# A change to a kernel

A Trainium2 kernel in raw Bass. Each change is traced through the code before it is run; then its result is given, and at the end why.

## The inputs

From the reference program:

~~~python
kernel_name = 'mk_conv_preact_d1_conv_nchw64_r2_faa51e'
_drawn_inputs = setup_inputs
def setup_inputs(seed: int=0):
    np.random.seed(seed)
    _w = jnp.asarray
    def _rec_inputs():
        import jax
        import jax.numpy as jnp
        _gk = jax.random.key(seed)
        x = 7.22e-05 + 1 * jax.random.normal(jax.random.fold_in(_gk, 1), (32, 32, 32, 32), jnp.float32)
        return x
    x = _rec_inputs()
    def _L0_conv_setup():
        import jax, jax.numpy as jnp
        import numpy as np
        PS = 8
        E = 8
        def patchify(x, ps):
            B, C, h, w = x.shape
            nv, nh = (h // ps, w // ps)
            xp = jnp.pad(x, ((0, 0), (0, 0), (1, 1), (1, 1)))
            k = ps + 2
            iv = jnp.arange(nv)[:, None] * ps + jnp.arange(k)[None, :]
            ih = jnp.arange(nh)[:, None] * ps + jnp.arange(k)[None, :]
            win = xp[:, :, iv[:, None, :, None], ih[None, :, None, :]]
            return win.reshape(B * nv * nh, C, k, k)
        def unpatchify(y, h, w, ps):
            y = y[:, :, 1:-1, 1:-1]
            nv, nh = (h // ps, w // ps)
            C = y.shape[1]
            p = y.reshape(-1, C, nv * nh, ps * ps)
            B = p.shape[0]
            p = p.transpose(0, 1, 3, 2)
            p = p.reshape(B, C, ps, ps, nv, nh)
            p = p.transpose(0, 1, 4, 2, 5, 3)
            return p.reshape(B, C, h, w)
        key = jax.random.key(seed)
        k1, k2, k3 = jax.random.split(key, 3)
        C = 32
        x = jax.random.normal(k1, (32, C, 32, 32), dtype=jnp.float32)
        Wg = jax.random.normal(k2, (C, E), dtype=jnp.float32) * 0.05
        bg = jnp.zeros((E,), dtype=jnp.float32)
        Wexp = jax.random.normal(k3, (E, C, C, 3, 3), dtype=jnp.float32) * 0.05
        bexp = jnp.zeros((E, C), dtype=jnp.float32)
        return {'x': x, 'Wg': Wg, 'bg': bg, 'Wexp': Wexp, 'bexp': bexp}
    _L0_conv_all = _L0_conv_setup()
    _L0_conv_in = {k: v for k, v in _L0_conv_all.items() if k in ('Wg', 'bg', 'Wexp', 'bexp')}
    del _L0_conv_all
    return {'x': x, 'L0_conv_Wg': _L0_conv_in['Wg'], 'L0_conv_bg': _L0_conv_in['bg'], 'L0_conv_Wexp': _L0_conv_in['Wexp'], 'L0_conv_bexp': _L0_conv_in['bexp']}
def setup_inputs(seed=0):
    import zlib
    import numpy as np
    out = dict(_drawn_inputs(seed))
    spreads = {'L0_conv_bg': (0.0, 0.1), 'L0_conv_bexp': (0.0, 0.8)}
    factors = {}
    for name, (base, spread) in spreads.items():
        noise = np.random.default_rng([zlib.crc32(name.encode()), seed]).standard_normal(out[name].shape)
        drawn = base * np.exp(spread * noise) if base else spread * noise
        out[name] = jnp.asarray(drawn.astype(out[name].dtype))
    for name, factor in factors.items():
        out[name] = (out[name] * factor).astype(out[name].dtype)
    return out
~~~

## The kernel

This version passes the check below.

~~~python
from contextlib import ExitStack
import concourse.bass as bass
from concourse import mybir
B, C, H, W = 32, 32, 32, 32
E, TAPS, PS = 8, 3, 8
NB = 5
NP = NB * NB
KEEP = H // PS
GI, GROUPS = 4, B // 4
GN = GI * NP
PIX = PS * PS
WIN = PS + 2
PITCH = NB * PS + 2
KROWS = PS * WIN
KC = TAPS * C + 1
KP = KC + 1
KW = 128
NW = TAPS * C
WG = C // 16
PARTS = 3
LOT, LOTS = NB, NP // NB
CH = 5
CHUNKS = [(t, min(CH, NW - t)) for t in range(0, NW, CH)]
NCH = len(CHUNKS)
NCB = 4
XB = 4
SQ = 32
HALF = H * W // 2
C_ID, C_BG, C_CODE, C_OWNED, C_OWN, C_SPAN, C_END = 0, 64, 72, 200, 400, 656, 912
ROUTING_AT = ({11: "logits", 14: "select"}, {1: "logits", 5: "select"})
CHUNKS_AT = ((15, 16, 17, 18, 19, 20, 21, 22, 23, 24), (6, 8, 10, 12, 14, 16, 17, 19, 21, 22))
EARLY = 2
PART_LOTS = ((0, EARLY), (EARLY, LOTS))
READS = 2 * GI
LATE_AT = {4: 2, 6: 3, 8: 4}
WARM_UP = (8, 4)
FULL_ROWS = KEEP * PS + 1
def group_order(g):
    has_next, steady = g + 1 < GROUPS, min(g, 1)
    chunks = [("chunk", c) for c in range(NCH)] if has_next else []
    order = []
    for n in range(NP):
        order.append(("conv", n))
        if n in ROUTING_AT[steady] and has_next:
            order.append((ROUTING_AT[steady][n],))
        if n in CHUNKS_AT[steady]:
            order += chunks[:2]
            chunks = chunks[2:]
    return order + chunks
def build(nc, x, gates, weights, consts, ones, out):
    fp32, bf16 = mybir.dt.float32, mybir.dt.bfloat16
    ALU, ACT, AX = mybir.AluOpType, mybir.ActivationFunctionType, mybir.AxisListType
    with ExitStack() as ctx:
        def sb(name, shape, dt=fp32):
            return ctx.enter_context(nc.sbuf_tensor(name, shape, dt))
        def bank(name, banks=1):
            return ctx.enter_context(nc.psum_tensor(name, [128, 512 * banks], fp32))
        def sem(name):
            return ctx.enter_context(nc.semaphore(name))
        XG = [sb(f"XG{u}", [128, GN, KROWS]) for u in range(2)]
        WS = [sb(f"WS{u}", [128, NW, GN]) for u in range(2)]
        XT = [sb(f"XT{i}", [128, H * W]) for i in range(XB)]
        XN = sb("XN", [128, PITCH * PITCH])
        WIND = sb("WIND", [128, NP * WIN * WIN])
        YT = sb("YT", [128, 2, NP * C])
        BLK = sb("BLK", [128, H * W])
        WPF = sb("WPF", [128, NW * KP + KW - KP], bf16)
        CONST = sb("CONST", [128, C_END])
        GATE = sb("GATE", [128, 2 * E * NP])
        STATS = sb("STATS", [128, 12])
        MV = sb("MV", [128, 2])
        VAR, LN, ROOT, RSTD, NEWT = (sb(n, [128, 1]) for n in ("VAR", "LN", "ROOT", "RSTD", "NEWT"))
        SUMS = sb("SUMS", [128, NP])
        ROWS = sb("ROWS", [128, PITCH, NB])
        SHARE = sb("SHARE", [128, 2 * E])
        LOGIT, LMINUS, LEXP, LCODE = (sb(n, [128, E]) for n in ("LOGIT", "LMINUS", "LEXP", "LCODE"))
        LMAX, LSUM, LPICK, PROB = (sb(n, [128, 1]) for n in ("LMAX", "LSUM", "LPICK", "PROB"))
        HOT = sb("HOT", [128, 128], bf16)
        HOTT = sb("HOTT", [128, GN], bf16)
        PTWO = sb("PTWO", [128, 2])
        PBM = [sb(f"PBM{i}", [128, KEEP * W]) for i in range(2)]
        def wide(co, kx):
            at = (co * TAPS + kx) * KP
            return WPF[:, at:at + KW]
        IDB = CONST[:].bitcast(bf16)[:, 2 * C_ID:2 * C_ID + 128]
        BG = CONST[0:GN, C_BG:C_BG + E]
        WROW = WG * TAPS * KP
        spare = XG[1][:].rearrange("p n k -> p (n k)")
        W0 = spare[:, 0:WROW]
        WPART = spare[:, 1024:1024 + PARTS * WROW // 2].bitcast(bf16).rearrange("p (t f) -> p t f", t=PARTS)
        conv_bank = [bank(f"conv_bank{i}") for i in range(NCB)]
        chunk_bank = [bank(f"chunk_bank{i}") for i in range(NCB)]
        windows_dram = [nc.dram_tensor(f"windows{u}", (GI * C * NP, WIN * WIN), fp32).ap() for u in range(2)]
        x_loaded = [sem(f"x_loaded{i}") for i in range(XB)]
        w_loaded, const_loaded, gate_loaded = sem("w_loaded"), sem("const_loaded"), sem("gate_loaded")
        half_loaded = [sem(f"half_loaded{h}") for h in range(2)]
        rest_ready, part_ready, wp_loaded = sem("rest_ready"), sem("part_ready"), sem("wp_loaded")
        wind_zeroed, pads_set, wp_zeroed = sem("wind_zeroed"), sem("pads_set"), sem("wp_zeroed")
        ones_set = [sem(f"ones_set{u}") for u in range(2)]
        chain = sem("chain")
        var_ready, ln_done, root_ready = sem("var_ready"), sem("ln_done"), sem("root_ready")
        normalised = sem("normalised")
        strip_ready, windows_written = sem("strip_ready"), sem("windows_written")
        share_ready = sem("share_ready")
        early_filled, late_filled = sem("early_filled"), sem("late_filled")
        part_loaded = [[sem(f"part_loaded{u}_{part}") for part in range(2)] for u in range(2)]
        logits_done = sem("logits_done")
        centred, exp_done = sem("centred"), sem("exp_done")
        onehot_ready, select_done, select_copied = sem("onehot_ready"), sem("select_done"), sem("select_copied")
        prob_ready, prob_done, prob_copied = sem("prob_ready"), sem("prob_done"), sem("prob_copied")
        chunk_done, chunk_copied, chunk_copied_dve = sem("chunk_done"), sem("chunk_copied"), sem("chunk_copied_dve")
        conv_done, lot_turned = sem("conv_done"), sem("lot_turned")
        out_ready, out_stored = sem("out_ready"), sem("out_stored")
        x_rows = x.rearrange("(g b) c h w -> g (b c) (h w)", b=GI)
        out_rows = out.rearrange("(g b) c h w -> g (b c) (h w)", b=GI)
        def middle_tap(u, lot):
            first, middle, third = (XG[u][ky * C:(ky + 1) * C].rearrange("p (b n) k -> p b n k", b=GI)
                                    [:, :, lot * LOT:(lot + 1) * LOT] for ky in range(TAPS))
            return [(middle[:, :, :, 0:KROWS - WIN], first[:, :, :, WIN:KROWS]),
                    (middle[:, :, :, KROWS - WIN:KROWS], third[:, :, :, KROWS - 2 * WIN:KROWS - WIN])]
        def copied(g, c):
            if g > 0:
                return chunk_copied, NCH // 2 + (g - 1) * NCH + c + 1
            return (chunk_copied_dve if c % 2 else chunk_copied), c // 2 + 1
        def x_arrived(g):
            return x_loaded[g % XB], 32 * (g // XB + (g % XB > 0))
        def writes_done(g):
            return 16 * KEEP * (g + 1)
        def weights_of(g, c):
            t, n = CHUNKS[c]
            return WS[g % 2][0:KC, t:t + n, :], chunk_bank[c % NCB][0:KC, 0:n * GN].rearrange("p (t n) -> p t n", n=GN)
        def window_copies():
            area, row = WIN * WIN, NP * WIN * WIN
            copies = [(bass.AP(WIND, KEEP * area, [[row, 128], [NB * area, KEEP], [WIN, WIN]]),
                       bass.AP(XN, KEEP * PS, [[PITCH * PITCH, 128], [PS * PITCH, KEEP], [PITCH, WIN]])),
                      (bass.AP(WIND, KEEP * NB * area, [[row, 128], [area, NB], [1, WIN]]),
                       bass.AP(XN, KEEP * PS * PITCH, [[PITCH * PITCH, 128], [PS, NB], [1, WIN]]))]
            copies += [(bass.AP(WIND, v * NB * area, [[row, 128], [area, KEEP], [WIN, WIN], [1, WIN]]),
                        bass.AP(XN, v * PS * PITCH, [[PITCH * PITCH, 128], [PS, KEEP], [PITCH, WIN], [1, WIN]]))
                       for v in range(KEEP)]
            return copies
        block = ctx.enter_context(nc.Block())
        @block.sync
        def _(sp):
            def load_x(g):
                for h in range(2):
                    half = slice(h * HALF, (h + 1) * HALF)
                    sp.dma_start(XT[g % XB][:, half], x_rows[g][:, half]
                                 ).then_inc(half_loaded[h] if g == 0 else x_loaded[g % XB], 16)
            def write_strip(g, v):
                u, last = g % 2, NP if v == KEEP - 1 else (v + 1) * NB
                if g > 1 and v == 0:
                    for part in range(2):
                        sp.wait_ge(part_loaded[u][part], 16 * READS * (g // 2))
                sp.wait_ge(strip_ready, g * KEEP + v + 1)
                sp.dma_start(windows_dram[u].rearrange("(p k) w -> p k w", k=NP)[:, v * NB:last, :],
                             WIND[:, v * NB * WIN * WIN:last * WIN * WIN].rearrange("p (k w) -> p k w", w=WIN * WIN)
                             ).then_inc(windows_written, 16)
            def write_windows(g):
                for v in range(KEEP):
                    write_strip(g, v)
            def read_patches(g):
                u = g % 2
                sp.wait_ge(windows_written, writes_done(g))
                for part, (lo, hi) in enumerate(PART_LOTS):
                    if g > 1:
                        sp.wait_ge(conv_done, LOTS * (g - 2) + hi)
                    for b in range(GI):
                        some = slice(b * NP + lo * LOT, b * NP + hi * LOT)
                        for ky in (0, 2):
                            sp.dma_start(XG[u][ky * C:(ky + 1) * C, some],
                                         windows_dram[u].rearrange("(n j) w -> j n w", j=C)
                                         [:, some, ky * WIN:ky * WIN + KROWS]
                                         ).then_inc(part_loaded[u][part], 16)
            def stores(g):
                for q in range(2):
                    sp.wait_ge(out_ready, g * 2 + q + 1)
                    sp.dma_start(out_rows[g][:, q * HALF:(q + 1) * HALF],
                                 XT[g % XB][:, q * HALF:(q + 1) * HALF]).then_inc(out_stored, 16)
            def spread(part):
                sp.wait_ge(part_ready, part + 1)
                if part == 0:
                    sp.wait_ge(wp_zeroed, 1)
                sp.dma_start(WPF[part * E:(part + 1) * E, 0:NW * KP],
                             WPART[:, part, :]).then_inc(wp_loaded, 16)
            def set_ones(u):
                sp.dma_start(XG[u][TAPS * C:KC].rearrange("p n k -> p (n k)"), ones).then_inc(ones_set[u], 16)
            load_x(0)
            set_ones(0)
            spread(0)
            load_x(1)
            spread(1)
            write_strip(0, 0)
            spread(2)
            for v in range(1, KEEP):
                write_strip(0, v)
            read_patches(0)
            load_x(2)
            write_windows(1)
            sp.wait_ge(wp_loaded, 16 * PARTS)
            set_ones(1)
            read_patches(1)
            load_x(3)
            for g in range(GROUPS):
                if g > 0:
                    stores(g - 1)
                if g > 0 and g + XB - 1 < GROUPS:
                    sp.wait_ge(out_stored, 32 * g)
                    load_x(g + XB - 1)
                if g + 2 < GROUPS:
                    write_windows(g + 2)
                    read_patches(g + 2)
            stores(GROUPS - 1)
            sp.wait_ge(out_stored, 32 * GROUPS)
        @block.gpsimd
        def _(pool):
            nc.gpsimd.memset(WPF[:].bitcast(fp32), 0.0).then_inc(wp_zeroed, 1)
            area = WIN * WIN
            edges = (bass.AP(WIND, KEEP * area, [[NP * area, 128], [NB * area, KEEP], [1, area]]),
                     WIND[:, KEEP * NB * area:NP * area])
            for part in range(PARTS - 1):
                pool.wait_ge(part_ready, part + 1)
                if part == 1:
                    pool.wait_ge(normalised, 1)
                nc.gpsimd.tensor_tensor(W0, W0, WPART[:, part, :], ALU.subtract).then_inc(rest_ready, 1)
                if part == 0:
                    for edge in edges:
                        nc.gpsimd.memset(edge, 0.0).then_inc(wind_zeroed, 1)
            pool.wait_ge(rest_ready, PARTS - 1)
            nc.gpsimd.tensor_copy(WPART[:, PARTS - 1, :], W0).then_inc(part_ready, 1)
        @block.vector
        def _(dve):
            steps = [0]
            def then_next(ins):
                steps[0] += 1
                ins.then_inc(chain, 1)
                dve.wait_ge(chain, steps[0])
            def statistics(g):
                if g > 0:
                    dve.wait_ge(*x_arrived(g))
                for h in range(2):
                    if g == 0:
                        dve.wait_ge(half_loaded[h], 16)
                    last = nc.vector.bn_stats(STATS[:, 6 * h:6 * h + 6], XT[g % XB][:, HALF * h:HALF * (h + 1)])
                then_next(last)
                then_next(nc.vector.bn_aggr(MV[:], STATS[:]))
                nc.vector.tensor_scalar(VAR[:], MV[:, 1:2], 1e-5, None, ALU.add).then_inc(var_ready, 1)
            def deviation(g):
                dve.wait_ge(root_ready, g + 1)
                then_next(nc.vector.scalar_tensor_tensor(NEWT[:], ROOT[:], ROOT[:], VAR[:], ALU.mult, ALU.mult))
                then_next(nc.vector.tensor_scalar(NEWT[:], NEWT[:], -0.5, 1.5, ALU.mult, ALU.add))
                then_next(nc.vector.tensor_tensor(RSTD[:], ROOT[:], NEWT[:], ALU.mult))
            def normalise(g):
                if g > 0:
                    dve.wait_ge(strip_ready, KEEP * g)
                inside = bass.AP(XN, PITCH + 1, [[PITCH * PITCH, 128], [PITCH, H], [1, W]])
                nc.vector.tensor_scalar(inside, XT[g % XB][:].rearrange("p (h w) -> p h w", w=W),
                                        MV[:, 0:1], RSTD[:],
                                        ALU.subtract, ALU.mult).then_inc(normalised, 1)
                dve.wait_ge(normalised, g + 1)
            def windows(g):
                dve.wait_ge(windows_written, writes_done(g - 1))
                copies = window_copies()
                for to, source in copies[:2]:
                    nc.vector.tensor_copy(to, source)
                for to, source in copies[2:]:
                    nc.vector.tensor_copy(to, source).then_inc(strip_ready, 1)
            def sums(g):
                then_next(nc.vector.tensor_reduce(
                    ROWS[:, 0:FULL_ROWS, :],
                    bass.AP(XN, 0, [[PITCH * PITCH, 128], [PITCH, FULL_ROWS], [PS, NB], [1, WIN]]), AX.X, ALU.add))
                then_next(nc.vector.tensor_reduce(
                    SUMS[:].rearrange("p (v h) -> p v h", v=NB),
                    bass.AP(ROWS, 0, [[PITCH * NB, 128], [PS * NB, NB], [1, NB], [NB, WIN]]), AX.X, ALU.add))
                product = BLK[:, 0:2 * E * NP].rearrange("p (e k) -> p e k", k=NP)
                then_next(nc.vector.tensor_tensor(product, bass.AP(SUMS, 0, [[NP, 128], [0, 2 * E], [1, NP]]),
                                                  GATE[:].rearrange("p (e k) -> p e k", k=NP), ALU.mult))
                nc.vector.tensor_reduce(SHARE[:], product, AX.X, ALU.add).then_inc(share_ready, 1)
            def routing(g):
                dve.wait_ge(logits_done, g + 1)
                then_next(nc.vector.scalar_tensor_tensor(LOGIT[0:GN], chunk_bank[0][0:GN, 0:E],
                                                         1.0 / (WIN * WIN), BG, ALU.mult, ALU.add))
                then_next(nc.vector.tensor_reduce(LMAX[0:GN], LOGIT[0:GN], AX.X, ALU.max))
                nc.vector.tensor_scalar(LMINUS[0:GN], LOGIT[0:GN], LMAX[0:GN], None,
                                        ALU.subtract).then_inc(centred, 1)
                dve.wait_ge(centred, g + 1)
                then_next(nc.vector.scalar_tensor_tensor(LCODE[0:GN], LMINUS[0:GN], 0.0,
                                                         CONST[0:GN, C_CODE:C_CODE + E], ALU.is_ge, ALU.mult))
                then_next(nc.vector.tensor_reduce(LPICK[0:GN], LCODE[0:GN], AX.X, ALU.min))
                nc.vector.tensor_scalar(HOT[0:GN], CONST[0:GN, C_CODE:C_CODE + 128], LPICK[0:GN], None, ALU.is_equal).then_inc(onehot_ready, 1)
                dve.wait_ge(exp_done, g + 1)
                nc.vector.reciprocal(PROB[0:GN], LSUM[0:GN]).then_inc(prob_ready, 1)
            def selection(g):
                dve.wait_ge(select_done, g + 1)
                nc.vector.tensor_copy(HOTT[:], chunk_bank[1][:, 0:GN]).then_inc(select_copied, 1)
            def probabilities(g):
                dve.wait_ge(prob_done, g + 1)
                nc.vector.tensor_copy(PTWO[:], chunk_bank[3][:, 0:2]).then_inc(prob_copied, 1)
            def prob_map(g):
                dve.wait_ge(prob_copied, g + 1)
                span = [CONST[:, C_SPAN + KEEP * W * i:C_SPAN + KEEP * W * (i + 1)] for i in range(2)]
                then_next(nc.vector.tensor_scalar(PBM[g % 2][:], span[0], PTWO[:, 0:1], None, ALU.mult))
                then_next(nc.vector.scalar_tensor_tensor(PBM[g % 2][:], span[1], PTWO[:, 1:2], PBM[g % 2][:],
                                                         ALU.mult, ALU.add))
            def early_lots(g):
                u = g % 2
                dve.wait_ge(part_loaded[u][0], 16 * READS * (g // 2 + 1))
                for lot in range(EARLY):
                    for to, source in middle_tap(u, lot):
                        last = nc.vector.tensor_copy(to, source)
                    last.then_inc(early_filled, 1)
            def turn_lot(g, lot):
                at = g * LOTS + lot
                dve.wait_ge(conv_done, at + 1)
                to = bass.AP(YT, lot * LOT * C, [[2 * NP * C, 128], [C, LOT], [NP * C, 2], [1, C]])
                nc.vector.transpose(to, conv_bank[at % NCB][:, 0:LOT * PIX].rearrange("p (n s q) -> p n s q", s=2, q=SQ)
                                    ).then_inc(lot_turned, 1)
            def finish(g):
                dve.wait_ge(lot_turned, (g + 1) * LOTS)
                blocks = bass.AP(YT, 0, [[2 * NP * C, 128], [NB, KEEP], [1, KEEP], [NP * C, 2], [NP, C]])
                then_next(nc.vector.transpose(
                    bass.AP(BLK, 0, [[H * W, 128], [PS * W, KEEP], [PS, KEEP], [W, PS], [1, PS]]), blocks))
                for v in range(KEEP):
                    prob = bass.AP(PBM[g % 2], v * W, [[KEEP * W, 128], [0, PS], [1, W]])
                    strip = BLK[:, v * PS * W:(v + 1) * PS * W].rearrange("p (i h) -> p i h", i=PS)
                    last = nc.vector.scalar_tensor_tensor(strip, strip, 0.0, prob, ALU.max, ALU.mult)
                then_next(last)
                for q in range(2):
                    rows = XT[g % XB][:, q * HALF:(q + 1) * HALF]
                    nc.vector.tensor_tensor(rows, BLK[:, q * HALF:(q + 1) * HALF], rows, ALU.add).then_inc(out_ready, 1)
            def first_chunk(c):
                dve.wait_ge(chunk_done, c + 1)
                to, source = weights_of(0, c)
                nc.vector.tensor_copy(to, source).then_inc(chunk_copied_dve, 1)
            for region in (XN[:], HOT[:], ROWS[:]):
                nc.vector.memset(region, 0.0).then_inc(pads_set, 1)
            statistics(0)
            deviation(0)
            dve.wait_ge(pads_set, 3)
            normalise(0)
            dve.wait_ge(gate_loaded, 16)
            sums(0)
            statistics(1)
            dve.wait_ge(const_loaded, 16)
            routing(0)
            selection(0)
            for c in range(1, NCH, 2):
                first_chunk(c)
            early_lots(0)
            probabilities(0)
            prob_map(0)
            deviation(1)
            normalise(1)
            sums(1)
            windows(1)
            for g in range(GROUPS):
                if g + 1 < GROUPS:
                    routing(g + 1)
                if g + 2 < GROUPS:
                    statistics(g + 2)
                if g + 1 < GROUPS:
                    selection(g + 1)
                    probabilities(g + 1)
                if g > 0:
                    finish(g - 1)
                if g + 1 < GROUPS:
                    prob_map(g + 1)
                turn_lot(g, 0)
                if g + 2 < GROUPS:
                    deviation(g + 2)
                    normalise(g + 2)
                    windows(g + 2)
                turn_lot(g, 1)
                if g + 2 < GROUPS:
                    sums(g + 2)
                turn_lot(g, 2)
                turn_lot(g, 3)
                if g + 1 < GROUPS:
                    early_lots(g + 1)
                turn_lot(g, 4)
            finish(GROUPS - 1)
        @block.scalar
        def _(act):
            def root(g):
                act.wait_ge(var_ready, g + 1)
                nc.scalar.activation(LN[:], VAR[:], ACT.Ln).then_inc(ln_done, 1)
                act.wait_ge(ln_done, g + 1)
                nc.scalar.activation(ROOT[:], LN[:], ACT.Exp, scale=-0.5).then_inc(root_ready, 1)
            def exponent(g):
                act.wait_ge(centred, g + 1)
                nc.scalar.activation(LEXP[0:GN], LMINUS[0:GN], ACT.Exp, accum_out=LSUM[0:GN]).then_inc(exp_done, 1)
            def chunk(g, c):
                act.wait_ge(chunk_done, g * NCH + c + 1)
                to, source = weights_of(g, c)
                nc.scalar.copy(to, source).then_inc(chunk_copied, 1)
            def late_lot(g, lot):
                act.wait_ge(part_loaded[g % 2][1], 16 * READS * (g // 2 + 1))
                for to, source in middle_tap(g % 2, lot):
                    last = nc.scalar.copy(to, source)
                last.then_inc(late_filled, 1)
            act.dma_start(W0, weights).then_inc(w_loaded, 16)
            nc.scalar.preload_act_table_set("natural_log_exp_and_others")
            act.dma_start(CONST[:], consts).then_inc(const_loaded, 16)
            act.dma_start(GATE[:], gates).then_inc(gate_loaded, 16)
            act.wait_ge(w_loaded, 16)
            nc.scalar.copy(WPART[:, 0, :], W0).then_inc(part_ready, 1)
            root(0)
            act.wait_ge(rest_ready, 1)
            nc.scalar.copy(WPART[:, 1, :], W0).then_inc(part_ready, 1)
            act.wait_ge(wind_zeroed, 2)
            act.wait_ge(normalised, 1)
            copies = window_copies()
            for to, source in copies[:2]:
                nc.scalar.copy(to, source)
            for to, source in copies[2:]:
                nc.scalar.copy(to, source).then_inc(strip_ready, 1)
            root(1)
            exponent(0)
            for c in range(0, NCH, 2):
                chunk(0, c)
            for g in range(GROUPS):
                for step in group_order(g):
                    if step[0] == "logits":
                        exponent(g + 1)
                        if g + 2 < GROUPS:
                            root(g + 2)
                    elif step[0] == "conv" and step[1] in LATE_AT:
                        late_lot(g, LATE_AT[step[1]])
                    elif step[0] == "chunk":
                        chunk(g + 1, step[1])
        @block.tensor
        def _(pe):
            def logits(g):
                pe.wait_ge(share_ready, g + 1)
                for i in range(2):
                    last = nc.tensor.matmul(chunk_bank[0][0:GN, 0:E],
                                            CONST[:, C_OWNED + GN * i:C_OWNED + GN * (i + 1)],
                                            SHARE[:, E * i:E * (i + 1)], start=i == 0, stop=i == 1)
                last.then_inc(logits_done, 1)
            def select(g):
                pe.wait_ge(onehot_ready, g + 1)
                nc.tensor.matmul(chunk_bank[1][:, 0:GN], HOT[0:GN, :], IDB[0:GN, 0:GN],
                                 start=True, stop=True).then_inc(select_done, 1)
            def probabilities(g):
                pe.wait_ge(prob_ready, g + 1)
                if g > 0:
                    pe.wait_ge(prob_copied, g)
                for i in range(2):
                    last = nc.tensor.matmul(chunk_bank[3][:, i:i + 1],
                                            CONST[0:GN, C_OWN + 128 * i:C_OWN + 128 * (i + 1)],
                                            PROB[0:GN], start=True, stop=True)
                last.then_inc(prob_done, 1)
            def chunk(g, c):
                t, n = CHUNKS[c]
                if c == 0:
                    pe.wait_ge(select_copied, g + 1)
                if c == 3 and g > 0:
                    pe.wait_ge(prob_copied, g + 1)
                if c >= NCB:
                    pe.wait_ge(*copied(g, c - NCB))
                for j in range(n):
                    kx, co = divmod(t + j, C)
                    last = nc.tensor.matmul(chunk_bank[c % NCB][:, j * GN:(j + 1) * GN],
                                            wide(co, kx), HOTT[:], start=True, stop=True)
                last.then_inc(chunk_done, 1)
            def conv(g, n):
                at = g * LOTS + n // LOT
                for kx in range(TAPS):
                    for b in range(GI):
                        patch = b * NP + n
                        o = conv_bank[at % NCB][b * C:(b + 1) * C, n % LOT * PIX:(n % LOT + 1) * PIX]
                        taps = bass.AP(XG[g % 2], patch * KROWS + kx, [[GN * KROWS, KC], [WIN, PS], [1, PS]])
                        last = nc.tensor.matmul(o, WS[g % 2][0:KC, kx * C:(kx + 1) * C, patch], taps,
                                                start=kx == 0, stop=kx == TAPS - 1)
                return last
            def warm_up(times):
                wide = CONST[:].bitcast(bf16)
                for _ in range(times):
                    nc.tensor.matmul(conv_bank[NCB - 1][:], wide[:, 0:128], wide[:, 0:512], start=True, stop=True)
            pe.wait_ge(const_loaded, 16)
            pe.wait_ge(normalised, 1)
            warm_up(WARM_UP[0])
            logits(0)
            warm_up(WARM_UP[1])
            select(0)
            pe.wait_ge(wp_loaded, 16 * PARTS)
            for c in range(NCH):
                chunk(0, c)
            for g in range(GROUPS):
                for c in (NCH - 2, NCH - 1):
                    pe.wait_ge(*copied(g, c))
                if g == 0:
                    probabilities(0)
                if g < 2:
                    pe.wait_ge(ones_set[g], 16)
                for step in group_order(g):
                    if step[0] == "conv":
                        n = step[1]
                        at = g * LOTS + n // LOT
                        if n % LOT == 0 and n < EARLY * LOT:
                            pe.wait_ge(early_filled, g * EARLY + n // LOT + 1)
                        if n % LOT == 0 and n >= EARLY * LOT:
                            pe.wait_ge(late_filled, g * (LOTS - EARLY) + (n // LOT - EARLY + 1))
                        if n % LOT == 0 and at >= NCB:
                            pe.wait_ge(lot_turned, at - NCB + 1)
                        last = conv(g, n)
                        if n % LOT == LOT - 1:
                            last.then_inc(conv_done, 1)
                    elif step[0] == "logits":
                        logits(g + 1)
                    elif step[0] == "select":
                        select(g + 1)
                        probabilities(g + 1)
                    else:
                        chunk(g + 1, step[1])
def constants(bg):
    import numpy as np
    c = np.zeros((128, C_END), np.float32)
    one = np.float32(1.0).view(np.uint32) >> 16
    c[:, C_ID:C_ID + 64] = (np.eye(128) * one).astype(np.uint16).view(np.float32)
    c[:, C_BG:C_BG + E] = bg
    for b in range(GI):
        for ch in range(C):
            p, first = b * C + ch, NP * ch // C
            for i in range(2):
                if first + i < NP:
                    c[b * NP + first + i, C_OWN + 128 * i + p] = 1.0
                    c[p, C_OWNED + GN * i + b * NP + first + i] = 1.0
                for v in range(KEEP):
                    for h in range(KEEP):
                        own = (NP * ch + NB * v + h) // C == first + i
                        at = C_SPAN + KEEP * W * i + v * W + h * PS
                        c[p, at:at + PS] = float(own)
    c[:, C_CODE:C_CODE + 128] = 1.0
    for part in range(PARTS):
        c[:, C_CODE + part * E:C_CODE + (part + 1) * E] = np.arange(E) - E
    return c
def gate_layout(wg):
    import numpy as np
    m = NP * np.arange(C)[:, None] + np.arange(NP)[None, :]
    second = m // C - m[:, :1] // C
    rows = np.transpose(wg[m % C], (0, 2, 1))
    out = np.stack([np.where((second == i)[:, None, :], rows, np.float32(0)) for i in range(2)], 1)
    return np.ascontiguousarray(np.tile(out.reshape(C, 2 * E * NP), (GI, 1)), np.float32)
def weight_layout(wexp, bexp):
    import numpy as np
    out = np.zeros((E, C, TAPS, KP), np.float32)
    out[:, :, :, 0:TAPS * C] = np.transpose(wexp, (0, 1, 4, 3, 2)).reshape(E, C, TAPS, TAPS * C)
    out[:, :, 0, TAPS * C] = bexp
    return out.reshape(E * C // WG, WG * TAPS * KP)
def kernel(x, L0_conv_Wg, L0_conv_bg, L0_conv_Wexp, L0_conv_bexp):
    import numpy as np
    import concourse.bacc as bacc
    from concourse.bass_utils import run_bass_kernel_spmd
    nc = bacc.Bacc("TRN2", target_bir_lowering=False, num_devices=1)
    given = {"x": x, "gates": gate_layout(np.asarray(L0_conv_Wg)),
             "weights": weight_layout(np.asarray(L0_conv_Wexp), np.asarray(L0_conv_bexp))}
    arrays = {name: np.ascontiguousarray(a) for name, a in given.items()}
    arrays["consts"] = constants(np.asarray(L0_conv_bg))
    arrays["ones"] = np.ones((1, GN * KROWS), np.float32)
    args = [nc.dram_tensor(name, a.shape, mybir.dt.from_np(a.dtype), kind="ExternalInput").ap()
            for name, a in arrays.items()]
    out = nc.dram_tensor("out", (B, C, H, W), mybir.dt.float32, kind="ExternalOutput").ap()
    build(nc, *args, out)
    result = run_bass_kernel_spmd(nc, [arrays], core_ids=[0])
    return result.results[0]["out"]
~~~

## The check

Each version is built for the chip and then run in the instruction-level simulator with its race detector on. The run must end, and the outputs must be finite and agree with the reference within bounds. A version can fail by a data race, a semaphore race, a deadlock, NaN or inf, wrong values, a read of memory that it has not written, or a refusal by the build. The simulator fills memory that was never written with NaN and refuses most reads of bytes that still belong to an earlier tile. The race detector takes semaphore waits and drains, with what follows from them, as order. Queue order serves between TensorE's matmuls and transposes, except in the row-tile case below; on another engine it does not order a compute instruction's write after an earlier compute instruction's read, whatever the distance. It also counts as data races, when nothing orders them, two engines on one PSUM bank and 32-partition quadrant, reads included; two matmuls from different row tiles of one tiling mode into one bank and quadrant; and two Pool instructions in which different Q7 cores both read or both write the same 16 partitions, the cores being counted from each operand's start partition. A wait on an engine's compute instruction covers its earlier compute instructions. Most reads of SBUF or PSUM bytes last written under another tensor's name are refused, padding included.

## Change 1, to the kernel above

~~~diff
--- before.py
+++ after.py
@@ -28,10 +28,12 @@
 HALF = H * W // 2
 C_ID, C_BG, C_CODE, C_OWNED, C_OWN, C_SPAN, C_END = 0, 64, 72, 200, 400, 656, 912
 ROUTING_AT = ({11: "logits", 14: "select"}, {1: "logits", 5: "select"})
-CHUNKS_AT = ((15, 16, 17, 18, 19, 20, 21, 22, 23, 24), (6, 8, 10, 12, 14, 16, 17, 19, 21, 22))
+CHUNKS_AT = ((14, 17, 19, 22, 24), (7, 12, 14, 17, 19))
+BURST = NCB
 EARLY = 2
 PART_LOTS = ((0, EARLY), (EARLY, LOTS))
 READS = 2 * GI
+PAIRED = (3, 4)
 LATE_AT = {4: 2, 6: 3, 8: 4}
 WARM_UP = (8, 4)
 FULL_ROWS = KEEP * PS + 1
@@ -44,8 +46,8 @@
         if n in ROUTING_AT[steady] and has_next:
             order.append((ROUTING_AT[steady][n],))
         if n in CHUNKS_AT[steady]:
-            order += chunks[:2]
-            chunks = chunks[2:]
+            order += chunks[:BURST]
+            chunks = chunks[BURST:]
     return order + chunks
 def build(nc, x, gates, weights, consts, ones, out):
     fp32, bf16 = mybir.dt.float32, mybir.dt.bfloat16
@@ -58,7 +60,7 @@
         def sem(name):
             return ctx.enter_context(nc.semaphore(name))
         XG = [sb(f"XG{u}", [128, GN, KROWS]) for u in range(2)]
-        WS = [sb(f"WS{u}", [128, NW, GN]) for u in range(2)]
+        WS = [sb(f"WS{u}", [128, 2, NW, GN // 2]) for u in range(2)]
         XT = [sb(f"XT{i}", [128, H * W]) for i in range(XB)]
         XN = sb("XN", [128, PITCH * PITCH])
         WIND = sb("WIND", [128, NP * WIN * WIN])
@@ -128,7 +130,12 @@
             return 16 * KEEP * (g + 1)
         def weights_of(g, c):
             t, n = CHUNKS[c]
-            return WS[g % 2][0:KC, t:t + n, :], chunk_bank[c % NCB][0:KC, 0:n * GN].rearrange("p (t n) -> p t n", n=GN)
+            return (WS[g % 2][0:KC, :, t:t + n, :].rearrange("p i t j -> p t i j"),
+                    chunk_bank[c % NCB][0:KC, 0:n * GN].rearrange("p (t i j) -> p t i j", i=2, j=GN // 2))
+        def weights_at(g, kx, b, n, images):
+            half = GN // 2
+            at = b % 2 * NW * half + kx * half + b // 2 * NP + n
+            return bass.AP(WS[g % 2], at, [[NW * GN, KC], [TAPS * half, images * C]])
         def window_copies():
             area, row = WIN * WIN, NP * WIN * WIN
             copies = [(bass.AP(WIND, KEEP * area, [[row, 128], [NB * area, KEEP], [WIN, WIN]]),
@@ -228,6 +235,12 @@
                         nc.gpsimd.memset(edge, 0.0).then_inc(wind_zeroed, 1)
             pool.wait_ge(rest_ready, PARTS - 1)
             nc.gpsimd.tensor_copy(WPART[:, PARTS - 1, :], W0).then_inc(part_ready, 1)
+            for g in range(1, GROUPS):
+                pool.wait_ge(part_loaded[g % 2][0], 16 * READS * (g // 2 + 1))
+                for lot in range(EARLY):
+                    for to, source in middle_tap(g % 2, lot):
+                        last = nc.gpsimd.tensor_copy(to, source)
+                    last.then_inc(early_filled, 1)
         @block.vector
         def _(dve):
             steps = [0]
@@ -313,8 +326,16 @@
                 at = g * LOTS + lot
                 dve.wait_ge(conv_done, at + 1)
                 to = bass.AP(YT, lot * LOT * C, [[2 * NP * C, 128], [C, LOT], [NP * C, 2], [1, C]])
-                nc.vector.transpose(to, conv_bank[at % NCB][:, 0:LOT * PIX].rearrange("p (n s q) -> p n s q", s=2, q=SQ)
-                                    ).then_inc(lot_turned, 1)
+                then_next(nc.vector.transpose(to, conv_bank[at % NCB][:, 0:LOT * PIX].rearrange("p (n s q) -> p n s q", s=2, q=SQ)
+                                    ))
+                for b in range(1, GI, 2):
+                    some = slice(b * C, (b + 1) * C)
+                    pairs = len(PAIRED)
+                    to = YT[some, :, (lot * LOT + PAIRED[0]) * C:(lot * LOT + PAIRED[0] + pairs) * C
+                            ].rearrange("p s (n c) -> p n s c", c=C)
+                    last = nc.vector.transpose(to, conv_bank[at % NCB][some, LOT * PIX:(LOT + pairs) * PIX]
+                                               .rearrange("p (n s q) -> p n s q", s=2, q=SQ))
+                last.then_inc(lot_turned, 1)
             def finish(g):
                 dve.wait_ge(lot_turned, (g + 1) * LOTS)
                 blocks = bass.AP(YT, 0, [[2 * NP * C, 128], [NB, KEEP], [1, KEEP], [NP * C, 2], [NP, C]])
@@ -375,8 +396,6 @@
                     sums(g + 2)
                 turn_lot(g, 2)
                 turn_lot(g, 3)
-                if g + 1 < GROUPS:
-                    early_lots(g + 1)
                 turn_lot(g, 4)
             finish(GROUPS - 1)
         @block.scalar
@@ -459,18 +478,27 @@
                 if c >= NCB:
                     pe.wait_ge(*copied(g, c - NCB))
                 for j in range(n):
-                    kx, co = divmod(t + j, C)
+                    co, kx = divmod(t + j, TAPS)
                     last = nc.tensor.matmul(chunk_bank[c % NCB][:, j * GN:(j + 1) * GN],
                                             wide(co, kx), HOTT[:], start=True, stop=True)
                 last.then_inc(chunk_done, 1)
             def conv(g, n):
                 at = g * LOTS + n // LOT
+                paired = n % LOT in PAIRED
                 for kx in range(TAPS):
-                    for b in range(GI):
+                    for half in range(2 if paired else 0):
+                        first = 2 * half * NP + n
+                        here = n % LOT * PIX
+                        across = (LOT + PAIRED.index(n % LOT)) * PIX - here
+                        o = bass.AP(conv_bank[at % NCB], half * 2 * C * 512 + here, [[512, 2 * C], [across, 2], [1, PIX]])
+                        taps = bass.AP(XG[g % 2], first * KROWS + kx,
+                                       [[GN * KROWS, KC], [NP * KROWS, 2], [WIN, PS], [1, PS]])
+                        last = nc.tensor.matmul(o, weights_at(g, kx, 2 * half, n, 2), taps, start=kx == 0, stop=kx == TAPS - 1)
+                    for b in range(0 if paired else GI):
                         patch = b * NP + n
                         o = conv_bank[at % NCB][b * C:(b + 1) * C, n % LOT * PIX:(n % LOT + 1) * PIX]
                         taps = bass.AP(XG[g % 2], patch * KROWS + kx, [[GN * KROWS, KC], [WIN, PS], [1, PS]])
-                        last = nc.tensor.matmul(o, WS[g % 2][0:KC, kx * C:(kx + 1) * C, patch], taps,
+                        last = nc.tensor.matmul(o, weights_at(g, kx, b, n, 1), taps,
                                                 start=kx == 0, stop=kx == TAPS - 1)
                 return last
             def warm_up(times):
@@ -517,7 +545,8 @@
     import numpy as np
     c = np.zeros((128, C_END), np.float32)
     one = np.float32(1.0).view(np.uint32) >> 16
-    c[:, C_ID:C_ID + 64] = (np.eye(128) * one).astype(np.uint16).view(np.float32)
+    order = np.arange(GN).reshape(GI // 2, 2, NP).transpose(1, 0, 2).reshape(-1)
+    c[0:GN, C_ID:C_ID + GN // 2] = np.ascontiguousarray(np.eye(GN)[:, order] * one, np.uint16).view(np.float32)
     c[:, C_BG:C_BG + E] = bg
     for b in range(GI):
         for ch in range(C):
~~~

### Trace

1. The hunks in order.
 - `CHUNKS_AT`, `BURST = NCB`, `PAIRED = (3, 4)`: the chunk schedule, and which patches of a lot are computed in pairs.
 - `group_order`: bursts of 4 chunks instead of 2.
 - `WS[u]`: `[128, 2, 96, 50]` instead of `[128, 96, 100]`, the same bytes.
 - `weights_of`, new `weights_at`: access patterns on `WS` and `chunk_bank`.
 - Pool: `middle_tap` copies for g = 1..7 into `XG[g % 2]`, incrementing `early_filled`.
 - `turn_lot`: a chained main transpose, then two 32-partition transposes from columns 320..447 of `conv_bank`.
 - DVE loop: `early_lots(g + 1)` removed.
 - `chunk`: `co, kx = divmod(t + j, TAPS)`.
 - `conv`: paired matmuls.
 - `constants`: a permuted identity at `C_ID`.

2. Chunk count. `NW` = 96 and `CH` = 5 give 20 chunks, the last of size 1. Five burst points of 4 emit all 20. For g = 0 the points are 14, 17, 19, 22, 24, with `select` at 14 appended before the burst. For g ≥ 1 they are 7, 12, 14, 17, 19, after `select` at 5. `chunk(g, 0)` therefore always follows its `select`.

3. Can a burst deadlock? In g = 0, PE at n = 14 runs `select(1)` and `probabilities(1)`, then `chunk(1,0)` waits `select_copied` 2 and `chunk(1,3)` waits `prob_copied` 2. DVE runs `routing(1)`, `statistics(2)`, `selection(1)`, `probabilities(1)` before `turn_lot(0, 0)`, and needs only PE work already issued, SP's `load_x(2)` and `exponent(1)`, which ACT meets at step 11 ahead of `root(3)`'s counterpart `root(2)`. Chunk 4 waits `copied(1, 0)`, which ACT supplies after `chunk_done`. In steady groups ACT meets chunks 0..3 at step 7 before `late_lot(g, 4)` at step 8; that lot is needed by PE only at n = 20, well after the burst. No cycle. Banks: a burst takes banks 0..3 once, and bank 3 is guarded by `prob_copied`, bank 1 by `select_copied`. Bank 0's logits were read by `routing` before the select on DVE.

4. Does the permutation agree with the weights? `order` reshapes 0..99 to [half][parity][n] and transposes to [parity][half][n]. Column parity·50 + half·25 + n holds patch (2·half + parity)·25 + n. `select` yields `HOT` row `order[col]` in column col. `weights_at` uses b % 2 · 4800 + kx·50 + (b // 2)·25 + n, the same i and j. `weights_of` splits the bank as (t i j) with j = 50, which matches. Column step 150 means co advances t by 3, agreeing with `divmod(t + j, TAPS)`. For 64 columns, co = 32 lands 32·150 = 4800 further, exactly the i = 1 block: image 2·half + 1. Largest case: b = 2, kx = 2, n = 24 starts at 100 + 49 = 149, and 149 + 63·150 = 9599, the row's last element.

5. The identity's encoding: 100 × 100 uint16 of 0x3f80 viewed as float32 is [100, 50], fitting `C_ID:C_ID + 50`. `ascontiguousarray` makes the view legal after the column permutation. `IDB[0:GN, 0:GN]` reads exactly it. The rest of the slot stays zero; what `warm_up` reads of it into bank 3 is finite.

6. Paired output. For n % 5 = 3: here = 192, across = 320 − 192 = 128. For 4: here = 256, across = 384 − 256 = 128. Columns end at 448, inside the 512. The offset half·64·512 starts at partition 64·half with 64 partitions, matching 64 stationary columns; the moving operand is 2 × 8 × 8 = 128. Image step `NP * KROWS` is right; the last tap offset is 2 + 77 = 79, inside a patch's 80. Partitions 0..31 of the pair get the even image at `here`; partitions 32..63 get the odd image at `across`. The other two blocks are cross products, finite.

7. Do the accumulate bits survive? The Trainium skill's PSUM page states that the first matmul of a group clears bits over the whole bank on the quadrants it writes and leaves data. Within one n, kx = 0 of half 0 clears quadrants 0 and 1, half 1 clears 2 and 3; kx = 1, 2 then accumulate in their own quadrants. The next n clears bits of finished columns only, so nothing is lost. K is 97 for every conv, so no two row tiles appear, and PE order serves.

8. `turn_lot`. The main transpose reads columns 0..319 on all partitions and writes wrong odd-image values for patches 3 and 4; b = 1 and b = 3 then rewrite `YT` on partitions 32..63 and 96..127 from columns 320..447. The shapes are [32, 2, 2, 32] on both sides, and the 32 × 32 blocks stay in their own partitions. Is the second write ordered after the first? `then_next` waits on `chain`, so yes. `last.then_inc(lot_turned, 1)` is one increment per lot and covers both small transposes; `pe.wait_ge(lot_turned, at - NCB + 1)` and `finish` hold. Columns 320..447 of odd quadrants were written before `conv_done`, on the final n % 5 = 4 matmul. `warm_up` leftovers in bank 3 there are overwritten by the start at kx = 0.

9. Pool copies: sources at partitions 0..31 and 64..95, destination 32..63, all SBUF, as Pool requires. Patterns have three free dimensions. Both copies per lot write disjoint columns (0..69 and 70..79 of each patch) with the same cores, counted from the operand's start.

10. Could Pool cores clash with the earlier `W0` subtraction? `W0` is `XG[1]` columns 0..587, written there by other cores on partitions 32..63, and the g = 1 copies write columns 0..799 of image 0. The chain is: both subtracts, `pool.wait_ge(rest_ready, PARTS - 1)`, `part_ready` 3, `spread(2)`, `sp.wait_ge(wp_loaded, 48)`, `read_patches(1)`, then Pool's `part_loaded[1][0]` wait at 128. Everything on those bytes, ACT's reads included, is ordered. The skill's GPSIMD warning that consecutive Pool instructions are no barrier is met by this wait.

11. Two engines now increment `early_filled`: DVE twice for g = 0, Pool for the rest. Could Pool's g = 1 increment satisfy PE's wait for 1 or 2? `read_patches(1)` needs `windows_written`, hence strips of DVE's `windows(1)`, which follow `early_lots(0)` on DVE. The wait on `strip_ready` covers those earlier increments, so Pool starts at 2. Values then run 3, 4 for g = 1 up to 16 for g = 7, matching `g * EARLY + n // LOT + 1`.

12. Reuse of `XG`. For g = 3, SP waits `conv_done` 5·1 + 2 = 7 before overwriting lots 0 and 1; that conv required `early_filled` 4, so Pool has finished reading g = 1. Pool's middle write for g = 3 follows the same DMA wait, so PE's g = 1 reads are done. ACT's late lots are different columns.

13. Did removing DVE's `early_lots` drop an order something else used? `windows` waits `windows_written` itself; `write_strip` waits `part_loaded` on SP; `turn_lot` waits `conv_done`. No other DVE access touches `XG`.

14. Weighing: no fault found. The riskiest new access is Pool's write to `XG[1]` bytes that held `W0`, together with the shared `early_filled`; `pool.wait_ge(part_loaded[g % 2][0], ...)` closes both through SP's waits. A smaller doubt is the builder's view of the paired matmul's [64, 2, 64] output, whose counts agree. The forecast is a pass.

Verdict before the run: it passes the check (chance of passing: 84 in 100).

### Result

The version passed the check. It also gave the right result on a Trainium2 chip.

## Why change 1 passed

A near version failed with a data race:

~~~text
RaceCondition: Single-core race (core 0)
WRITE(YT) without proper synchronization with prior op WRITE(YT) which is DVE instruction #74, but this WRITE is only synchronized with DVE instructions through #73.
Prior Instruction I-528 : DVE StreamTranspose wait:S[conv_done]>=1 out=[dt.float32@YT_set:[[1600, 128], [32, 5], [800, 2], [1, 32]]] in=[dt.float32@conv_bank0_set:[[512, 128], [1, 320]]] 
Current Instruction I-529 : DVE StreamTranspose out=[dt.float32@YT_set+51296:[[1600, 32], [32, 2], [800, 2], [1, 32]]] in=[dt.float32@conv_bank0_set+16704:[[512, 32], [1, 128]]] 
Prior Instruction Traceback:
  File
~~~

From that version to this one:

~~~diff
--- before.py
+++ after.py
@@ -327,6 +327,6 @@
                 dve.wait_ge(conv_done, at + 1)
                 to = bass.AP(YT, lot * LOT * C, [[2 * NP * C, 128], [C, LOT], [NP * C, 2], [1, C]])
-                nc.vector.transpose(to, conv_bank[at % NCB][:, 0:LOT * PIX].rearrange("p (n s q) -> p n s q", s=2, q=SQ)
-                                    )
+                then_next(nc.vector.transpose(to, conv_bank[at % NCB][:, 0:LOT * PIX].rearrange("p (n s q) -> p n s q", s=2, q=SQ)
+                                    ))
                 for b in range(1, GI, 2):
                     some = slice(b * C, (b + 1) * C)
~~~

In each lot `turn_lot` writes the same `YT` bytes twice. The main transpose turns columns 0 to 319 of all partitions. For patches 3 and 4 on partitions 32..63 and 96..127 it puts cross products into `YT`. The two small transposes then overwrite them with the odd images' values from columns 320 to 447. The second write must follow the first.

`then_next(nc.vector.transpose(to, conv_bank[at % NCB]` keeps this right: it increments `chain`, then makes DVE wait for that count before the small transposes issue.

The near version had the same transposes without `then_next`. Its message names I-528, writing `[32, 5], [800, 2], [1, 32]` on 128 partitions, and I-529, starting at `YT_set+51296`. That offset is 32·1600 + 96: partition 32, patch 3 of lot 0. I-529 was ordered only after DVE instructions through #73, and I-528 is #74.

The deciding rule, from the message, is the race detector's: DVE queue order does not order these two writes. The Vector page measures stale same-engine reads after writes; by its model of held instructions I-529, whose operands start in another quadrant than I-528's, would start only when I-528 has finished, but the detector did not count that as order.

The other new sharing also holds. Pool's copies into `XG` follow their `part_loaded` waits, and DVE's two `early_filled` increments precede Pool's through `strip_ready` and the window DMAs. The chip run of the passing version gave the right result; the near version on a chip is not run.

The trace in hindsight. The forecast was right. Step 8 decided it: it asked whether the second `YT` write is ordered after the first and closed on `then_next`, the very call that the near version lacks. Step 14 ranked Pool's write to the old `W0` bytes as the riskiest access, while the near failure lay in `YT`. The result settles step 14's doubt about the paired matmul's `[64, 2, 64]` output: the build accepted it, and the values agreed in the simulator and on the chip.

To carry over. When a change makes a Vector instruction overwrite part of what an earlier Vector instruction wrote, look for a semaphore wait between the two writes, since the race detector did not take queue order for it.
